# Attention stage: the dropped-chunk mask columns built on GpSimd instead of VectorE, with new handshakes for the chunk scores and the mask

A Trainium2 kernel in raw Bass, reviewed for correctness before it was run.

## The reference

~~~python
import numpy as np
import jax
import jax.numpy as jnp
def _softmax(x, axis=-1):
    return jax.nn.softmax(x, axis=axis)
def _gelu(x):
    return jax.nn.gelu(x, approximate=True)
def _silu(x):
    return jax.nn.silu(x)
def _sigmoid(x):
    return jax.nn.sigmoid(x)
def _layernorm(x, axis=-1, eps=1e-05):
    m = jnp.mean(x, axis=axis, keepdims=True)
    v = jnp.var(x, axis=axis, keepdims=True)
    return (x - m) / jnp.sqrt(v + eps)
def _scatter_add(tgt, idx, src, axis=0):
    return tgt.at[idx].add(src)
def _segment_sum(src, seg, n):
    return jax.ops.segment_sum(src, seg, n)
kernel_name = 'mk_sandwich_d2_jaxref_r8_62d920'
def setup_inputs(seed: int=0):
    np.random.seed(seed)
    _w = jnp.asarray
    def _L0_attn_setup():
        import math
        import jax, jax.numpy as jnp
        import numpy as np
        IN_F, OUT_F, HID = (512, 512, 512)
        WINDOW, STRIPES = (6, 3)
        def make_sparse_mask(n_in=IN_F, n_out=OUT_F, window=WINDOW, stripes=STRIPES):
            m = np.zeros((n_in, n_out), dtype=np.float32)
            stride = int(math.sqrt(n_in))
            for k in range(stripes):
                ps = stride * k
                for i in range(0, n_in, window):
                    m[ps + i:ps + i + window, i:i + window] = 1.0
            mb = m.astype(bool)
            return jnp.asarray((mb | mb.T).astype(np.float32))
        key = jax.random.key(seed)
        k1, k2, k3, k4 = jax.random.split(key, 4)
        scale = 1.0 / math.sqrt(IN_F)
        x = jax.random.normal(k1, (8, 96, IN_F), dtype=jnp.float32)
        w1 = jax.random.normal(k2, (HID, IN_F), dtype=jnp.float32) * scale
        w2 = jax.random.normal(k3, (OUT_F, HID), dtype=jnp.float32) * scale
        b2 = jax.random.normal(k4, (OUT_F,), dtype=jnp.float32) * scale
        return {'x': x, 'w1': w1, 'w2': w2, 'b2': b2, 'sparse_mask': make_sparse_mask()}
    _L0_attn_in = _L0_attn_setup()
    def _L0_ffn_setup():
        import jax, jax.numpy as jnp
        import numpy as np
        H = 512
        I = 1376
        R = 32
        NLEV = 16
        Q_ZERO = 7.5
        Q_STEP = 0.005
        LR_SCALE = 0.02
        def _qlinear(x, q, scale, A, Bm):
            w = (q.astype(jnp.float32) - Q_ZERO) * (scale * Q_STEP)[:, None]
            y = jnp.einsum('bsh,oh->bso', x, w)
            return y + LR_SCALE * (x @ A @ Bm)
        key = jax.random.key(seed)
        ks = jax.random.split(key, 13)
        B, S = (2, 256)
        inp = {'x': jax.random.normal(ks[0], (B, S, H), jnp.float32), 'gate_q': jax.random.randint(ks[1], (I, H), 0, NLEV, jnp.int32), 'gate_scale': jax.random.uniform(ks[2], (I,), jnp.float32), 'gate_A': jax.random.normal(ks[3], (H, R), jnp.float32), 'gate_B': jax.random.normal(ks[4], (R, I), jnp.float32), 'up_q': jax.random.randint(ks[5], (I, H), 0, NLEV, jnp.int32), 'up_scale': jax.random.uniform(ks[6], (I,), jnp.float32), 'up_A': jax.random.normal(ks[7], (H, R), jnp.float32), 'up_B': jax.random.normal(ks[8], (R, I), jnp.float32), 'down_q': jax.random.randint(ks[9], (H, I), 0, NLEV, jnp.int32), 'down_scale': jax.random.uniform(ks[10], (H,), jnp.float32), 'down_A': jax.random.normal(ks[11], (I, R), jnp.float32), 'down_B': jax.random.normal(ks[12], (R, H), jnp.float32)}
        return inp
    _L0_ffn_in = _L0_ffn_setup()
    def _L1_attn_setup():
        import jax, jax.numpy as jnp
        import numpy as np
        import math
        HIDDEN = 512
        N_HEADS = 32
        N_KV_HEADS = 8
        HEAD_DIM = HIDDEN // N_HEADS
        GROUPS = N_HEADS // N_KV_HEADS
        ROPE_THETA = 10000.0
        TOKEN_BUDGET = 128
        INIT_BUDGET = 128
        RECENT_BUDGET = 128
        CHUNK = 16
        B, S = (1, 256)
        def _rotate_half(x):
            x1, x2 = jnp.split(x, 2, axis=-1)
            return jnp.concatenate([-x2, x1], axis=-1)
        def _rope(seq_len, dtype):
            inv_freq = 1.0 / ROPE_THETA ** (jnp.arange(0, HEAD_DIM, 2, dtype=jnp.float32) / HEAD_DIM)
            freqs = jnp.arange(seq_len, dtype=jnp.float32)[:, None] * inv_freq[None, :]
            emb = jnp.concatenate([freqs, freqs], axis=-1)
            return (jnp.cos(emb).astype(dtype), jnp.sin(emb).astype(dtype))
        key = jax.random.key(seed)
        ks = jax.random.split(key, 5)
        sc = 0.02
        return {'hidden_states': jax.random.normal(ks[0], (B, S, HIDDEN), dtype=jnp.float32), 'wq': jax.random.normal(ks[1], (N_HEADS * HEAD_DIM, HIDDEN), dtype=jnp.float32) * sc, 'wk': jax.random.normal(ks[2], (N_KV_HEADS * HEAD_DIM, HIDDEN), dtype=jnp.float32) * sc, 'wv': jax.random.normal(ks[3], (N_KV_HEADS * HEAD_DIM, HIDDEN), dtype=jnp.float32) * sc, 'wo': jax.random.normal(ks[4], (HIDDEN, N_HEADS * HEAD_DIM), dtype=jnp.float32) * sc}
    _L1_attn_in = _L1_attn_setup()
    def _L1_ffn_setup():
        import jax, jax.numpy as jnp
        import numpy as np
        ALPHA = 32
        R = 16
        SCALING = ALPHA / R
        key = jax.random.key(seed)
        k1, k2, k3, k4 = jax.random.split(key, 4)
        B_, S, D = (4, 256, 512)
        H, r, O = (8, R, 512)
        x = jax.random.normal(k1, (B_, S, D), dtype=jnp.float32)
        A = jax.random.normal(k2, (H, r, D), dtype=jnp.float32) * 0.02
        Bm = jax.random.normal(k3, (H, O, r), dtype=jnp.float32) * 0.02
        Wr = jax.random.normal(k4, (H, D), dtype=jnp.float32) * 0.02
        br = jnp.zeros((H,), dtype=jnp.float32)
        return {'x': x, 'A': A, 'B': Bm, 'Wr': Wr, 'br': br}
    _L1_ffn_in = _L1_ffn_setup()
    _d = {'L0_attn_x': _L0_attn_in['x'], 'L0_attn_w1': _L0_attn_in['w1'], 'L0_attn_w2': _L0_attn_in['w2'], 'L0_attn_b2': _L0_attn_in['b2'], 'L0_attn_sparse_mask': _L0_attn_in['sparse_mask'], 'L0_ffn_gate_q': _L0_ffn_in['gate_q'], 'L0_ffn_gate_scale': _L0_ffn_in['gate_scale'], 'L0_ffn_gate_A': _L0_ffn_in['gate_A'], 'L0_ffn_gate_B': _L0_ffn_in['gate_B'], 'L0_ffn_up_q': _L0_ffn_in['up_q'], 'L0_ffn_up_scale': _L0_ffn_in['up_scale'], 'L0_ffn_up_A': _L0_ffn_in['up_A'], 'L0_ffn_up_B': _L0_ffn_in['up_B'], 'L0_ffn_down_q': _L0_ffn_in['down_q'], 'L0_ffn_down_scale': _L0_ffn_in['down_scale'], 'L0_ffn_down_A': _L0_ffn_in['down_A'], 'L0_ffn_down_B': _L0_ffn_in['down_B'], 'L1_attn_wq': _L1_attn_in['wq'], 'L1_attn_wk': _L1_attn_in['wk'], 'L1_attn_wv': _L1_attn_in['wv'], 'L1_attn_wo': _L1_attn_in['wo'], 'L1_ffn_A': _L1_ffn_in['A'], 'L1_ffn_B': _L1_ffn_in['B'], 'L1_ffn_Wr': _L1_ffn_in['Wr'], 'L1_ffn_br': _L1_ffn_in['br']}
    _x0 = _d['L0_attn_x']
    _d['L0_attn_x'] = jax.random.normal(jax.random.fold_in(jax.random.key(seed), 1), (2, 1024, 512), dtype=_x0.dtype)
    del _x0
    return _d
def reference(L0_attn_x, L0_attn_w1, L0_attn_w2, L0_attn_b2, L0_attn_sparse_mask, L0_ffn_gate_q, L0_ffn_gate_scale, L0_ffn_gate_A, L0_ffn_gate_B, L0_ffn_up_q, L0_ffn_up_scale, L0_ffn_up_A, L0_ffn_up_B, L0_ffn_down_q, L0_ffn_down_scale, L0_ffn_down_A, L0_ffn_down_B, L1_attn_wq, L1_attn_wk, L1_attn_wv, L1_attn_wo, L1_ffn_A, L1_ffn_B, L1_ffn_Wr, L1_ffn_br):
    def _L0_attn_ref(x, w1, w2, b2, sparse_mask):
        import math
        import jax, jax.numpy as jnp
        import numpy as np
        IN_F, OUT_F, HID = (512, 512, 512)
        WINDOW, STRIPES = (6, 3)
        def make_sparse_mask(n_in=IN_F, n_out=OUT_F, window=WINDOW, stripes=STRIPES):
            m = np.zeros((n_in, n_out), dtype=np.float32)
            stride = int(math.sqrt(n_in))
            for k in range(stripes):
                ps = stride * k
                for i in range(0, n_in, window):
                    m[ps + i:ps + i + window, i:i + window] = 1.0
            mb = m.astype(bool)
            return jnp.asarray((mb | mb.T).astype(np.float32))
        attn = jnp.einsum('ds,td->st', w1, w2) * sparse_mask
        y = jnp.einsum('bds,st->bdt', x, attn) + b2
        return jax.nn.gelu(y, approximate=False)
    def _L0_ffn_ref(x, gate_q, gate_scale, gate_A, gate_B, up_q, up_scale, up_A, up_B, down_q, down_scale, down_A, down_B):
        import jax, jax.numpy as jnp
        import numpy as np
        H = 512
        I = 1376
        R = 32
        NLEV = 16
        Q_ZERO = 7.5
        Q_STEP = 0.005
        LR_SCALE = 0.02
        def _qlinear(x, q, scale, A, Bm):
            w = (q.astype(jnp.float32) - Q_ZERO) * (scale * Q_STEP)[:, None]
            y = jnp.einsum('bsh,oh->bso', x, w)
            return y + LR_SCALE * (x @ A @ Bm)
        g = _qlinear(x, gate_q, gate_scale, gate_A, gate_B)
        u = _qlinear(x, up_q, up_scale, up_A, up_B)
        h = jax.nn.silu(g) * u
        return _qlinear(h, down_q, down_scale, down_A, down_B)
    def _L1_attn_ref(hidden_states, wq, wk, wv, wo):
        import jax, jax.numpy as jnp
        import numpy as np
        import math
        HIDDEN = 512
        N_HEADS = 32
        N_KV_HEADS = 8
        HEAD_DIM = HIDDEN // N_HEADS
        GROUPS = N_HEADS // N_KV_HEADS
        ROPE_THETA = 10000.0
        TOKEN_BUDGET = 128
        INIT_BUDGET = 128
        RECENT_BUDGET = 128
        CHUNK = 16
        B, S = (1, 256)
        def _rotate_half(x):
            x1, x2 = jnp.split(x, 2, axis=-1)
            return jnp.concatenate([-x2, x1], axis=-1)
        def _rope(seq_len, dtype):
            inv_freq = 1.0 / ROPE_THETA ** (jnp.arange(0, HEAD_DIM, 2, dtype=jnp.float32) / HEAD_DIM)
            freqs = jnp.arange(seq_len, dtype=jnp.float32)[:, None] * inv_freq[None, :]
            emb = jnp.concatenate([freqs, freqs], axis=-1)
            return (jnp.cos(emb).astype(dtype), jnp.sin(emb).astype(dtype))
        b, s, _ = hidden_states.shape
        dtype = hidden_states.dtype
        NEG = jnp.finfo(dtype).min
        q = (hidden_states @ wq.T).reshape(b, s, N_HEADS, HEAD_DIM).transpose(0, 2, 1, 3)
        k = (hidden_states @ wk.T).reshape(b, s, N_KV_HEADS, HEAD_DIM).transpose(0, 2, 1, 3)
        v = (hidden_states @ wv.T).reshape(b, s, N_KV_HEADS, HEAD_DIM).transpose(0, 2, 1, 3)
        cos, sin = _rope(s, dtype)
        q = q * cos[None, None] + _rotate_half(q) * sin[None, None]
        k = k * cos[None, None] + _rotate_half(k) * sin[None, None]
        k = jnp.repeat(k, GROUPS, axis=1)
        v = jnp.repeat(v, GROUPS, axis=1)
        scores = jnp.einsum('bhqd,bhkd->bhqk', q, k) / math.sqrt(HEAD_DIM)
        q_pos = jnp.arange(s)[:, None]
        k_pos = jnp.arange(s)[None, :]
        causal = k_pos <= q_pos
        masked = jnp.where(causal[None, None], scores, NEG)
        pad = -s % CHUNK
        padded = jnp.pad(masked, ((0, 0), (0, 0), (0, 0), (0, pad)), constant_values=NEG)
        n_chunks = (s + pad) // CHUNK
        chunk_max = padded.reshape(b, N_HEADS, s, n_chunks, CHUNK).max(axis=-1)
        k_top = min(max(3, TOKEN_BUDGET // CHUNK), n_chunks)
        _, topk_idx = jax.lax.top_k(chunk_max, k_top)
        chunk_mask = jnp.any(topk_idx[..., None] == jnp.arange(n_chunks), axis=-2)
        tok_mask = jnp.repeat(chunk_mask, CHUNK, axis=-1)[..., :s]
        init_mask = k_pos < INIT_BUDGET
        recent_mask = k_pos > q_pos - RECENT_BUDGET
        allowed = causal[None, None] & (tok_mask | init_mask[None, None] | recent_mask[None, None])
        final = jnp.where(allowed, scores, NEG)
        attn = jax.nn.softmax(final, axis=-1)
        out = jnp.einsum('bhqk,bhkd->bhqd', attn, v)
        out = out.transpose(0, 2, 1, 3).reshape(b, s, N_HEADS * HEAD_DIM)
        return out @ wo.T
    def _L1_ffn_ref(x, A, B, Wr, br):
        import jax, jax.numpy as jnp
        import numpy as np
        ALPHA = 32
        R = 16
        SCALING = ALPHA / R
        H = A.shape[0]
        router_logits = jnp.einsum('bsd,hd->bsh', x, Wr) + br
        scores = H * jax.nn.softmax(router_logits, axis=-1)
        low = jnp.einsum('bsd,hrd->bshr', x, A)
        out = jnp.einsum('bshr,hor,bsh->bso', low, B, scores)
        return SCALING * out
    x = L0_attn_x
    x = x + _layernorm(_L0_attn_ref(_layernorm(x, axis=-1), L0_attn_w1, L0_attn_w2, L0_attn_b2, L0_attn_sparse_mask), axis=-1)
    x = x + _layernorm(_L0_ffn_ref(_layernorm(x, axis=-1), L0_ffn_gate_q, L0_ffn_gate_scale, L0_ffn_gate_A, L0_ffn_gate_B, L0_ffn_up_q, L0_ffn_up_scale, L0_ffn_up_A, L0_ffn_up_B, L0_ffn_down_q, L0_ffn_down_scale, L0_ffn_down_A, L0_ffn_down_B), axis=-1)
    x = x + _layernorm(_L1_attn_ref(_layernorm(x, axis=-1), L1_attn_wq, L1_attn_wk, L1_attn_wv, L1_attn_wo), axis=-1)
    x = x + _layernorm(_L1_ffn_ref(_layernorm(x, axis=-1), L1_ffn_A, L1_ffn_B, L1_ffn_Wr, L1_ffn_br), axis=-1)
    return x
_drawn_inputs = setup_inputs
def setup_inputs(seed=0):
    import zlib
    import numpy as np
    out = dict(_drawn_inputs(seed))
    spreads = {'L1_ffn_br': (0.0, 0.1)}
    factors = {}
    for name, (base, spread) in spreads.items():
        noise = np.random.default_rng([zlib.crc32(name.encode()), seed]).standard_normal(out[name].shape)
        drawn = base * np.exp(spread * noise) if base else spread * noise
        out[name] = jnp.asarray(drawn.astype(out[name].dtype))
    for name, factor in factors.items():
        out[name] = (out[name] * factor).astype(out[name].dtype)
    return out
~~~

## The kernel before

This version passed the check below.

Parts that the change does not touch are left out, as marked.

~~~python
from contextlib import ExitStack
import numpy as np
import concourse.bass as bass
from concourse import mybir
F32 = mybir.dt.float32
BF16 = mybir.dt.bfloat16
F16 = mybir.dt.float16
I32 = mybir.dt.int32
ALU = mybir.AluOpType
ACT = mybir.ActivationFunctionType
AXX = mybir.AxisListType.X
ds = bass.ds
P = 128
BATCH, SEQ, D = 2, 1024, 512
TILES = BATCH * SEQ // P
SEQ_TILES = SEQ // P
DC = D // P
INNER = 1376
IT = (INNER + P - 1) // P
I_LAST = INNER - (IT - 1) * P
RANK = 32
Q_ZERO, Q_STEP, LR_SCALE = 7.5, 0.005, 0.02
HEADS, KV, HD = 32, 8, 16
GQ = HEADS // KV
CHUNK = 16
CPT = P // CHUNK
TOPK = 8
PARTS = 3
TERMS = 3
ROWS = TERMS * HD
MASK_AT = 64
LORA_H, LORA_R = 8, 16
EPS = 1e-5
NEG = -float(2.0 ** 100)
DROP = -60000.0
TAKEN = 3e38
QK = (HEADS + KV) * HD
QKV = QK + KV * HD
GROUPS = BATCH * KV
ST_TILE = (GQ + 1) * ROWS
ST_W = SEQ_TILES * ST_TILE
WIDE = 2 * ROWS
MASK_ROWS = (SEQ_TILES - 2) * CPT + 1
KROWS = MASK_AT + MASK_ROWS
X_AT = 0
CONST_AT = X_AT + TILES * D
REG = CONST_AT + 1152
SLOT = IT * D
UPQ_AT, DOWNQ_AT, GATEQ_AT = REG, REG + SLOT, REG + 2 * SLOT
WD_AT, HT_AT, WQKV_AT = DOWNQ_AT, UPQ_AT, GATEQ_AT
WU_AT = GATEQ_AT + 3 * DC * D
WG_AT = WU_AT + DC * INNER // 2
ATTN0_AT = WG_AT + DC * INNER // 2
GATE_LOW_AT = ATTN0_AT + DC * D
UP_LOW_AT = GATE_LOW_AT + INNER // 2
BOTH_A_AT = UP_LOW_AT + INNER // 2
WORK = BOTH_A_AT + DC * 2 * RANK
GATED_WORDS = 13312
DAT_AT = WORK + GATED_WORDS
DB_AT = DAT_AT + INNER
V_AT = REG
O_AT = V_AT + GROUPS * SEQ_TILES * 32
CWORK = O_AT + GROUPS * SEQ_TILES * GQ * HD
ARENA = 53100
class Count:
# ... lines 66 to 80 left out
    def wait_apart(self, eng, turnstile):
        self.wait(eng)
        eng.sem_inc(turnstile, 1)
class Mem:
    def __init__(self, nc, ctx):
        self.nc, self.ctx = nc, ctx
        self.arena = ctx.enter_context(nc.sbuf_tensor("arena", [P, ARENA], F32))
        self.banks = [ctx.enter_context(nc.psum_tensor(f"bank{i}", [P, 512], F32)) for i in range(8)]
# ... lines 89 to 95 left out
        self.ident_half = self.f16(c, P); c += P // 2
        self.chunk_before = self.f32(c, CPT); c += CPT
        self.chunk_own = self.f32(c, CPT); c += CPT
        self.cos = self.f32(c, SEQ_TILES * HD); c += SEQ_TILES * HD
        self.sin = self.f32(c, SEQ_TILES * HD); c += SEQ_TILES * HD
# ... lines 101 to 136 left out
    def sem(self, name):
        return self.ctx.enter_context(self.nc.semaphore(name))
def rstd_all(pool, m, seq, a=0, b=TILES):
# ... lines 140 to 146 left out
    seq.wait(pool)
    seq.mark(pool.tensor_tensor(out=scaled_mean, in0=mv[:, :, 0], in1=rstd, op=ALU.mult))
    seq.wait(pool)
    return pool.tensor_tensor(out=shift, in0=m.zero16[:, a:b], in1=scaled_mean, op=ALU.subtract)
# ... lines 151 to 158 left out
def branch_add(dve, m, seq, p, y, tile, last=False):
    x = m.x(tile)
    seq.mark(dve.scalar_tensor_tensor(out=m.ms[p], in0=m.mv[p][:, 0:1], scalar=-1.0, in1=m.rs[p],
                                      op0=ALU.mult, op1=ALU.mult))
    seq.mark(dve.scalar_tensor_tensor(out=x, in0=y, scalar=m.rs[p], in1=x, op0=ALU.mult, op1=ALU.add))
    seq.wait(dve)
    if last:
        return dve.tensor_scalar(out=x, in0=x, scalar1=m.ms[p], scalar2=None, op0=ALU.add)
    seq.mark(dve.tensor_scalar(out=x, in0=x, scalar1=m.ms[p], scalar2=None, op0=ALU.add))
    seq.wait_apart(dve, m.turnstile)
    seq.mark(dve.bn_stats(out=m.stats_x[p], in_=x))
# ... lines 170 to 173 left out
BRANCH_ADD_STEPS = 5
def low_factor(m, at):
    return m.f16(at, INNER)[0:TRIPLE, :]
TRIPLE = 3 * RANK
H_UNIT = 16.0
LOW_LOADS = 11
def load_gated_weights(sp, m, dram, GB, UB, down_scale):
# ... lines 181 to 186 left out
    sp.dma_start(m.scales, dram["scales"]).then_inc(m.low_in, 16)
    sp.dma_start(down_scale, dram["down_scale"].unsqueeze(0).to_broadcast([P, D])).then_inc(m.low_in, 16)
def setup_and_sparse(nc, m, s, dram):
    W2T, W1, MASK = (m.f32(GATEQ_AT + k * DC * D, DC * D) for k in range(3))
    attn0 = m.f32(ATTN0_AT, DC * D)
    B_ROWS, Y = 65, 4
# ... lines 193 to 197 left out
    GB, UB = take(INNER)[0:TRIPLE, :], take(INNER)[0:TRIPLE, :]
    gate_rest, up_rest = take(INNER)[0:TRIPLE, :], take(INNER)[0:TRIPLE, :]
    down_scale = take(D)
    WU, WG = m.f16(WU_AT, DC * INNER), m.f16(WG_AT, DC * INNER)
# ... lines 202 to 215 left out
    with nc.Block() as block:
# ... lines 217 to 238 left out
        def _(pool):
# ... lines 240 to 254 left out
            pool.tensor_copy(m.sin, cst[:, 4 * P:5 * P])
            pool.tensor_copy(m.chunk_before, cst[:, 5 * P:5 * P + CPT])
            pool.tensor_copy(m.chunk_own, cst[:, 5 * P + CPT:5 * P + 2 * CPT])
            for first, end in ((0, 4), (4, TILES)):
                pool.wait_ge(x_stats, end)
# ... lines 260 to 316 left out
        def _(act):
            act.sem_inc(gelu_ready, 2)
            def normed(k, p):
                act.activation(xn[p], m.x(k), ACT.Identity, bias=m.shift[:, ds(k, 1)],
# ... lines 321 to 357 left out
        def _(dve):
            dve.sem_inc(added, Y)
            def x_statistics(c):
                dve.wait_ge(x_in[c], 16)
# ... lines 362 to 366 left out
            def widen_down(i):
# ... lines 368 to 370 left out
                dve.scalar_tensor_tensor(out=m.f32(at, D), in0=m.i32(at, D), scalar=-Q_ZERO, in1=down_scale,
                                         op0=ALU.add, op1=ALU.mult)
            x_statistics(0)
            dve.wait_ge(b2_in, 48)
# ... lines 375 to 384 left out
            for sc in range(DC):
                dve.wait_ge(raw_ready, sc + 1)
                dve.tensor_tensor(out=attn0[:, sc * D:(sc + 1) * D], in0=m.banks[4 + sc][:, :],
                                  in1=MASK[:, sc * D:(sc + 1) * D], op=ALU.mult).then_inc(attn0_ready, 1)
            for c in range(1, 4):
                x_statistics(c)
            for u in range(TILES // 2):
# ... lines 392 to 394 left out
                if u == 2:
                    dve.wait_ge(m.low_in, 16 * LOW_LOADS)
                    for k, unit in ((0, 1.0), (1, 1.0 / H_UNIT)):
                        dve.tensor_scalar(out=m.scales[:, k * IT:(k + 1) * IT], in0=m.scales[:, k * IT:(k + 1) * IT],
                                          scalar1=Q_STEP * unit, scalar2=None, op0=ALU.mult)
                    dve.tensor_scalar(out=down_scale, in0=down_scale, scalar1=Q_STEP * H_UNIT, scalar2=None, op0=ALU.mult).then_inc(scaled, 1)
                if u == 3:
                    dve.wait_ge(scaled, 1)
# ... lines 403 to 408 left out
def gated(nc, m, s, dram):
    G = 4
    W = [m.f16(at, DC * INNER) for at in (WG_AT, WU_AT)]
# ... lines 412 to 429 left out
    HALF = 2 * IT
# ... lines 431 to 440 left out
    with nc.Block() as block:
# ... lines 442 to 445 left out
        def _(pe):
# ... lines 447 to 473 left out
            def down(g, t):
                pe.wait_ge(added, g * G + (t + 1))
                for i in range(IT):
                    r = rows(i)
                    h_high, h_rest = halves_of(HT_AT, i)
                    w_high, w_rest = halves_of(WD_AT, i)
                    for n, (left, right) in enumerate(((h_high, w_high), (h_high, w_rest), (h_rest, w_high))):
                        last = pe.matmul(m.banks[6 + t % 2][:, :], left[0:r, t * P:(t + 1) * P], right[0:r, :],
                                         start=i == 0 and n == 0, stop=i == IT - 1 and n == 2)
                last.then_inc(down_ready, 1)
# ... lines 484 to 512 left out
        def _(act):
# ... lines 514 to 532 left out
            def group(g, last_group):
# ... lines 534 to 548 left out
                if not last_group:
                    for t in range(G):
                        keep(g + 1, t)
                    keep_t(g + 1)
            act.sem_inc(xT_ready, 2)
            act.sem_inc(h_high_ready, 1)
            for i in range(IT):
                act.wait_ge(wd_summed, i + 1)
# ... lines 557 to 565 left out
        def _(dve):
            dve.sem_inc(combined, 2)
            dve.sem_inc(h_ready, 1)
            dve.sem_inc(h_rest_ready, 2)
            dve.sem_inc(added, 2)
            def x_parts(g, seq):
                cut = lambda x, t: x.rearrange("p (c n) -> p c n", c=DC)[:, :, t * P:(t + 1) * P]
# ... lines 573 to 590 left out
            def group(g, last_group):
                for i in range(IT):
                    r = rows(i)
                    for k, out in enumerate((gate[i % 2], up)):
# ... lines 595 to 599 left out
                        dve.scalar_tensor_tensor(out=out[0:r, :], in0=m.banks[k][0:r, :], scalar=m.scales[0:r, k * IT + i:k * IT + i + 1],
                                                 in1=low_sum[k][0:r, :], op0=ALU.mult, op1=ALU.add).then_inc(combined, 1)
                    dve.wait_ge(silu_ready, g * IT + (i + 1))
                    dve.wait_ge(combined, g * HALF + 2 * i + 4)
                    dve.wait_ge(h_rest_ready, g * IT + (i + 1))
                    dve.tensor_tensor(out=h[i % 2][0:r, :], in0=up[0:r, :],
                                      in1=silu[i % 2][0:r, :], op=ALU.mult).then_inc(h_ready, 1)
                    if i > 0:
                        part_h(g, i - 1)
# ... lines 609 to 655 left out
def project(nc, m, s, dram):
    W = m.f32(WQKV_AT, DC * QKV)
# ... lines 658 to 675 left out
    def q_of(ap, n):
        return heads(ap[:, 0:HEADS * HD]).unsqueeze(2).to_broadcast([P, HEADS, n, HD])
    def k_of(ap, n):
        return heads(ap[:, HEADS * HD:QK]).unsqueeze(2).to_broadcast([P, KV, n, HD])
    with nc.Block() as block:
        @block.sync
# ... lines 682 to 721 left out
        def _(act):
# ... lines 723 to 736 left out
            def cut(i, b):
# ... lines 738 to 742 left out
                act.activation(slots(q_rows[b])[:, :, 0:2, :], q_of(part[b][0], 2), ACT.Copy).then_inc(high_rows_ready, 1)
            act.sem_inc(v_ready, 2)
            act.wait_ge(rstd_ready, 1)
            act.wait_ge(v_blank, 1)
# ... lines 747 to 764 left out
        def _(pool):
# ... lines 766 to 768 left out
            rstd_all(pool, m, pool_seq).then_inc(rstd_ready, 1)
            pool.sem_inc(rotated_ready, 2)
            for b in range(2):
                pool.sem_inc(rows_out[b], 32)
            pool_seq.settle()
            with pool.Fori(0, SEQ_TILES) as i:
                for b in range(2):
                    sin = m.sin.rearrange("p (t d) -> p t d", d=HD)[:, ds(i, 1), :]
                    pool.wait_ge(rotated_ready, i * 2 + b + 1)
                    pool.wait_ge(raw_ready, i * 2 + b + 1)
                    pool.sem_inc(m.turnstile, 1)
                    h = HD // 2
                    for lo, hi in ((0, h), (h, 0)):
                        last = pool.tensor_tensor(out=heads(spun[b])[:, :, lo:lo + h], in0=heads(raw[b])[:, :, hi:hi + h],
                                                  in1=sin[:, :, lo:lo + h].to_broadcast([P, QK // HD, h]), op=ALU.mult)
                    last.then_inc(spun_ready, 1)
        @block.vector
        def _(dve):
            dve.wait_ge(rows_in, 16)
            for k in range(2):
                dve.memset(m.key_aug[k][32:MASK_AT, :], 0.0)
                dve.tensor_copy(m.key_aug[k][MASK_AT:KROWS, :], key_rows[MASK_AT:KROWS, :])
            with dve.Fori(0, SEQ_TILES) as i:
                dve_seq.enter(i, 4)
                cos = m.cos.rearrange("p (t d) -> p t d", d=HD)[:, ds(i, 1), :]
                for b in range(2):
                    k = i * 2 + b
                    dve.wait_ge(raw_ready, k + 1)
                    dve_seq.mark(dve.tensor_tensor(out=heads(rotated[b]), in0=heads(raw[b]),
                                                   in1=cos.to_broadcast([P, QK // HD, HD]), op=ALU.mult))
                    dve_seq.wait(dve)
                    dve.wait_ge(spun_ready, k + 1)
                    dve.tensor_tensor(out=rotated[b], in0=rotated[b], in1=spun[b], op=ALU.add).then_inc(rotated_ready, 1)
                for b in range(2):
                    k = i * 2 + b
                    high, low = part[b]
                    dve.wait_ge(high_ready, k + 1)
                    dve_seq.mark(dve.tensor_tensor(out=low, in0=rotated[b], in1=high, op=ALU.subtract))
                    dve.wait_ge(rows_out[b], i * 32 + 32)
                    q, kk = slots(q_rows[b]), slots(k_rows[b])
                    dve.tensor_copy(kk[:, :, 0:3:2, :], k_of(high, 2))
                    dve_seq.wait(dve)
                    dve.tensor_copy(kk[:, :, 1:2, :], k_of(low, 1))
                    dve.tensor_copy(q[:, :, 2:3, :], q_of(low, 1)).then_inc(rows_ready, 1)
            dve_seq.leave(SEQ_TILES)
def attention(nc, m, s, dram):
    take = m.taker(CWORK, WOT_AT)
    spare = m.taker(LWORK, WO_PARTS_AT)
    N = GQ * P
    CLOSES = 3
    BURST, PROBS = 3, 9
    ORDER = [7, 0, 4, 3, 6, 1, 5, 2]
    query_aug = [take(N, F16) for _ in ORDER]
    chunk_diag = [take(N, BF16) for _ in ORDER]
    staged = [take(SEQ_TILES * (GQ + 1) * WIDE, F16) for _ in range(2)]
    v_staged = [spare(SEQ_TILES * 32) for _ in range(2)]
    probs = [take(N) for _ in range(PROBS)]
    W_all = [take(MASK_AT + GQ * (MASK_ROWS + 1), F16) for _ in range(SEQ_TILES)]
    W = [w[:, MASK_AT:MASK_AT + GQ * (MASK_ROWS + 1)] for w in W_all]
    cmax = [take(GQ * 64) for _ in range(2)]
    left = [take(GQ * 64) for _ in range(2)]
    top = [take(GQ * TOPK) for _ in range(4)]
    own = [spare(GQ * CPT) for _ in range(4)]
    own_dropped = [take(GQ) for _ in range(4)]
    ot_pair = [spare(2 * P) for _ in range(SEQ_TILES // 2)]
    inverse = [take(4 * GQ) for _ in range(CLOSES)]
    o_staged = [spare(SEQ_TILES * GQ * HD) for _ in range(2)]
    neg_one = take(GQ)
    key_aug = m.key_aug
    score_bank, back_bank, turn_bank, sums_bank = m.banks[0:4], m.banks[4:6], m.banks[6], m.banks[7]
    AHEAD = len(score_bank)
    staged_in, v_in, stored = ([s(f"d_{name}{p}") for p in range(2)] for name in ("staged", "v_in", "stored"))
    top_turned, top_kept = s("d_top_turned"), s("d_top_kept")
    scored, reduced = s("d_scored"), s("d_reduced")
    mask_ready, minus_ready = s("d_mask"), s("d_minus")
    mask_turned, mask_kept = s("d_mask_turned"), s("d_mask_kept")
    masked_scored, probs_ready, summed = s("d_masked_scored"), s("d_probs"), s("d_summed")
    ot_ready = s("d_ot")
    w_blank, top_ready, own_ready, diag_ready = s("d_w_blank"), s("d_top"), s("d_own"), s("d_diag")
    wo_parted = s("d_wo_parted")
    gaps_blank = [s(f"d_gaps_blank{p}") for p in range(2)]
    dve_seq = Count(s("d_dve_seq"))
    back_at = [sum(i + 1 for i in ORDER[:n]) for n in range(SEQ_TILES + 1)]
    score_at = back_at
    drops_at = [sum(i >= 2 for i in ORDER[:n]) for n in range(SEQ_TILES)]
    SC, BK, TT = score_at[-1], back_at[-1], SEQ_TILES + 2
    def pieces(i, m):
        L = (i + 1) * P
        return [(h, max(m * N - h * L, 0), min((m + 1) * N - h * L, L)) for h in range(GQ) if h * L < (m + 1) * N and (h + 1) * L > m * N]
    def last_bank(i, h):
        return ((h + 1) * (i + 1) * P - 1) // N
    RING = SC + CLOSES
    assert BK % PROBS == 0 and BK % 2 == 0
    PAIR = 2 * SEQ_TILES
    class Step:
        def __init__(self, t, k):
            self.g, self.at, self.k, self.p = t * 2 + k // SEQ_TILES, k % SEQ_TILES, k, k // SEQ_TILES % 2
            self.i = ORDER[self.at]
            self.n, self.q = t * PAIR + k, t + k // PAIR
            self.exists = not isinstance(t, int) or 0 <= t * PAIR + k < GROUPS * SEQ_TILES
            self.slot = k % SEQ_TILES
    def closing(t, u):
        first = {0: 4, 1: 3, 2: 3}.get(u % 4)
        steps = [Step(t, k) for k in range(2 * (u - first), 2 * (u - 2))] if first else []
        return [st for st in steps if st.exists], Step(t, 2 * u).g, u % 4
    def is_first(g):
        return isinstance(g, int) and g == 0
    def ring_of_score(st, number):
        closes = 0 if is_first(st.g) else min((st.at + 1) // 2, CLOSES) - CLOSES
        return st.g * RING + (score_at[st.at] + number + closes)
    def ring_of_close(g, place):
        last = isinstance(g, int) and g == GROUPS
        return g * RING + ((0 if last else score_at[2 * place + 1]) + place - CLOSES)
    def bank_of_score(st, number):
        return ring_of_score(st, number) % AHEAD
    def closed_bank(g, place):
        return ring_of_close(g, place) % AHEAD
    def stages(t, u):
        return [[st for st in (Step(t, 2 * (u - n)), Step(t, 2 * (u - n) + 1)) if st.exists] for n in (0, 1, 2, 3, -1)]
    def schedule(t, u):
        front, mid, back, end, after = stages(t, u)
        scores = [("score", st, m) for st in front for m in range(st.i + 1)]
        tiles = [(st, j) for st in back for j in range(st.i + 1)]
        backs = [(n / (len(tiles) + 1.5), ("masked", *tile)) for n, tile in enumerate(tiles)]
        for first in range(0, len(tiles), BURST):
            at = min((first + BURST + 1.7) / (len(tiles) + 1.5), 0.985)
            backs.append((at, ("burst", tiles[first:first + BURST], 0)))
        backs += [(0.05, ("sums", st, 0)) for st in end[1:]]
        if closing(t, u)[0]:
            scores.insert(front[0].i + 1 if front else 0, ("close", None, 0))
        ahead, choice = 1, 1.6
        at, starts = 0.0, []
        for kind, st, n in scores:
            starts.append(at)
            if kind == "score":
                at += 0.65
                if n == st.i:
                    at += choice if st.i >= 2 else 0.2
            else:
                at += 0.5
        places = [(starts[max(n - ahead, 0)] / at if front else 0.99, x) for n, x in enumerate(scores)]
        places += backs
        places += [(f, ("turn_q", st, 0)) for f, st in zip((0.05, 0.25), after)]
        places += [(f, ("turn_mask", st, 0)) for f, st in zip((0.4, 0.8), mid)]
        if front and front[0].at == 4 and Step(t, 2 * u + 4).exists:
            places += [(f, ("turn_k", Step(t, 2 * u + 4), half)) for f, half in ((0.55, 0), (0.9, 1))]
        return [x for _, x in sorted(places, key=lambda x: x[0])]
# ... lines 916 to 921 left out
    with nc.Block() as block:
# ... lines 923 to 948 left out
        def _(pe):
            def turn_q(st):
# ... lines 951 to 957 left out
                last.then_inc(top_turned, 1)
            def turn_k(g, p, q, half, first, masks=None):
                if not first:
                    pe.wait_ge(top_kept, g * TT + half)
                if masks is not None:
                    pe.wait_ge(mask_kept, masks)
                if half == 0:
# ... lines 965 to 969 left out
            def turn_mask(st, last_q, next_k):
# ... lines 971 to 976 left out
                pe.wait_ge(minus_ready, st.n + 1)
                pe.wait_ge(mask_ready, st.n + 1)
                for h in range(GQ):
                    at = h * (MASK_ROWS + 1)
# ... lines 981 to 996 left out
            def masked_score(st, j):
# ... lines 998 to 1007 left out
                elif extra:
                    pe.wait_ge(diag_ready, st.g * (SEQ_TILES - 2) + (drops_at[st.at] + 1))
                    last = pe.matmul(bank[:, :], m.own_chunk, chunk_diag[st.slot], start=False, stop=True)
                last.then_inc(masked_scored, 1)
# ... lines 1012 to 1034 left out
            def body(t, u):
                for stage, st, n in schedule(t, u):
# ... lines 1037 to 1040 left out
                    elif stage == "turn_mask":
                        k_turned = u % 4 == 2 and st.k % 2 and Step(t, 2 * u + 4).exists
                        turn_mask(st, Step(t, 2 * u + 3), Step(t, 2 * u + 4) if k_turned else None)
                    elif stage == "score":
                        score(st, n)
# ... lines 1046 to 1059 left out
        def _(act):
            act.sem_inc(probs_ready, 2)
            def keep_k(g, p, half):
                act.wait_ge(top_turned, g * TT + (half + 1))
# ... lines 1064 to 1090 left out
            for half in range(2):
                keep_k(0, 0, half)
            for k in range(2):
                keep_q(Step(0, k))
            over_units(body)
        @block.vector
        def _(dve):
            dve.memset(staged[0].rearrange("p (v r) -> p v r", r=WIDE)[:, :, ROWS:WIDE], 0.0).then_inc(gaps_blank[0], 1)
            dve.sem_inc(reduced, AHEAD)
            dve.wait_ge(w_blank, 1)
            def finish(t, u):
                steps, g, place = closing(t, u)
                n, inv = len(steps), inverse[place]
                dve.wait_ge(scored, ring_of_close(g, place) + 1)
                x = score_bank[closed_bank(g, place)][:, 0:n * P].rearrange("p (h c) -> p h c", h=n * GQ)
                dve_seq.mark(dve.reciprocal(inv[:, 0:n * GQ].unsqueeze(2), x[:, :, HD:HD + 1]))
                if place == 0:
                    dve.wait_ge(stored[steps[0].p], steps[0].q * 16 + 16)
                dve_seq.wait(dve)
                for n, st in enumerate(steps):
                    at = st.i * GQ * HD
                    last = dve.tensor_tensor(out=o_staged[st.p][:, at:at + GQ * HD].rearrange("p (h d) -> p h d", h=GQ),
                                             in0=x[:, n * GQ:(n + 1) * GQ, 0:HD],
                                             in1=inv[:, n * GQ:(n + 1) * GQ].unsqueeze(2).to_broadcast([P, GQ, HD]), op=ALU.mult)
                last.then_inc(reduced, 1)
            def choose(front):
                p, p4 = front.k % 2, front.k % 4
                i = front.i
                n = (i + 1) * CPT
                cm, lf, tp = cmax[p], left[p], top[p4]
                if not (isinstance(front.n, int) and front.n < 4):
                    dve.wait_ge(minus_ready, front.n - 3)
                chunks = lambda x, h: x[:, h * n:(h + 1) * n]
                def reduce(number):
                    per = N // CHUNK
                    dve.wait_ge(scored, ring_of_score(front, number) + 1)
                    dve.tensor_reduce(out=cm[:, number * per:(number + 1) * per],
                                      in_=score_bank[bank_of_score(front, number)][:, :].rearrange("p (c d) -> p c d", d=CHUNK),
                                      axis=AXX, op=ALU.max).then_inc(reduced, 1)
                def peak(number):
                    per = GQ // (i + 1)
                    dve.wait_ge(scored, ring_of_score(front, number) + 1)
                    dve.tensor_reduce(out=tp.rearrange("p (h c) -> p h c", h=GQ)[:, number * per:(number + 1) * per, 0:1],
                                      in_=score_bank[bank_of_score(front, number)][:, :].rearrange("p (h d) -> p h d", h=per),
                                      axis=AXX, op=ALU.max).then_inc(reduced, 1)
                def best(h):
                    dve.wait_ge(reduced, ring_of_score(front, last_bank(i, h) + 1) + AHEAD)
                    dve.sem_inc(m.turnstile, 1)
                    dve_seq.mark(dve.max(out=tp[:, h * TOPK:(h + 1) * TOPK], in_=chunks(cm, h)))
                def drop(h):
                    dve_seq.mark(dve.match_replace(out=chunks(lf, h), in_to_replace=tp[:, h * TOPK:(h + 1) * TOPK],
                                                   in_values=chunks(cm, h), imm_value=TAKEN))
                if i < 2:
                    for number in range(i + 1):
                        peak(number)
                    dve.wait_ge(reduced, ring_of_score(front, i + 1) + AHEAD)
                    dve.sem_inc(top_ready, 1)
                    dve.sem_inc(mask_ready, 1)
                    return
                for number in range(i + 1):
                    reduce(number)
                    for h in range(GQ):
                        if last_bank(i, h) == number - 1:
                            best(h)
                for h in range(GQ):
                    if last_bank(i, h) == i:
                        best(h)
                dve_seq.wait(dve)
                dve.sem_inc(top_ready, 1)
                for h in range(GQ):
                    drop(h)
                dve_seq.wait(dve)
                w = W[i].rearrange("p (h r) -> p h r", h=GQ)
                lh = lf[:, 0:GQ * n].rearrange("p (h c) -> p h c", h=GQ)
                near = lh[:, :, (i - 1) * CPT:i * CPT]
                wide = lambda c: c.unsqueeze(1).to_broadcast([P, GQ, CPT])
                own3 = own[p4].rearrange("p (h c) -> p h c", h=GQ)
                dve_seq.mark(dve.scalar_tensor_tensor(out=own3, in0=near, scalar=1e38, in1=wide(m.chunk_own),
                                                      op0=ALU.is_lt, op1=ALU.mult))
                c = (i - 2) * CPT
                if i >= 3:
                    dve.tensor_scalar(out=w[:, :, 0:c], in0=lh[:, :, CPT:CPT + c], scalar1=1e38, scalar2=DROP,
                                      op0=ALU.is_lt, op1=ALU.mult)
                dve_seq.wait(dve)
                if not (isinstance(front.n, int) and front.n < 4):
                    dve.wait_ge(minus_ready, front.n - 2)
                dve.tensor_reduce(out=own_dropped[p4].unsqueeze(2), in_=own3, axis=AXX, op=ALU.add).then_inc(own_ready, 1)
                dve.scalar_tensor_tensor(out=w[:, :, c:c + CPT], in0=near, scalar=1e38, in1=wide(m.chunk_before),
                                         op0=ALU.is_lt, op1=ALU.mult).then_inc(mask_ready, 1)
            def body(t, u):
                front = stages(t, u)[0]
                for st in front[:1]:
                    choose(st)
                if closing(t, u)[0]:
                    finish(t, u)
                for st in front[1:]:
                    choose(st)
            over_units(body)
        @block.gpsimd
        def _(pool):
            for i in range(SEQ_TILES):
                pool.memset(W_all[i], 0.0)
            pool.memset(neg_one, -1.0).then_inc(w_blank, 1)
            pool.memset(staged[1].rearrange("p (v r) -> p v r", r=WIDE)[:, :, ROWS:WIDE], 0.0).then_inc(gaps_blank[1], 1)
            pool.sem_inc(summed, PROBS)
            for p in range(2):
                pool.sem_inc(stored[p], 16)
            pool.wait_ge(w_blank, 1)
            def mask_parts(st):
                p4 = st.k % 4
                pool.wait_ge(top_ready, st.n + 1)
                w = W[st.i].rearrange("p (h r) -> p h r", h=GQ)
                tp = top[p4].rearrange("p (h c) -> p h c", h=GQ)
                pool.tensor_tensor(out=w[:, :, MASK_ROWS - 1:MASK_ROWS], in0=tp[:, :, 0:1], in1=neg_one.unsqueeze(2),
                                   op=ALU.mult).then_inc(minus_ready, 1)
                if st.i >= 2:
                    pool.wait_ge(own_ready, st.g * (SEQ_TILES - 2) + (drops_at[st.at] + 1))
                    pool.sem_inc(m.turnstile, 1)
                    for h in range(GQ):
                        last = pool.tensor_scalar(out=chunk_diag[st.slot][:, h * P:(h + 1) * P], in0=m.ident_bf,
                                                  scalar1=own_dropped[p4][:, h:h + 1], scalar2=NEG, op0=ALU.mult, op1=ALU.mult)
                    last.then_inc(diag_ready, 1)
            def body(t, u):
                for st in stages(t, u)[0]:
                    mask_parts(st)
            over_units(body)
            wo, wo_high, wo_rest = output_weights(m)
            pool.wait_ge(m.last_in, 16 * LAST_LOADS)
            pool.tensor_scalar(out=wo, in0=wo, scalar1=WO_UNIT, scalar2=None, op0=ALU.mult).then_inc(wo_parted, 1)
            pool.wait_ge(wo_parted, 1)
            pool.tensor_copy(wo_high, wo).then_inc(wo_parted, 1)
            pool.wait_ge(wo_parted, 2)
            pool.tensor_tensor(out=wo_rest, in0=wo, in1=wo_high, op=ALU.subtract).then_inc(wo_parted, 1)
            pool.wait_ge(wo_parted, 3)
def load_last_weights(sp, m, dram):
    sp.dma_start(m.f32(WOT_AT, DC * D), dram["woT"]).then_inc(m.last_in, 16)
    sp.dma_start(m.f32(LOWW_AT, DC * LOW_N), dram["low_w"]).then_inc(m.last_in, 16)
    sp.dma_start(m.f32(LBT_AT, D), dram["lora_BT"]).then_inc(m.last_in, 16)
    sp.dma_start(m.f32(BR_AT, LORA_H)[0:1, :], dram["br"].rearrange("(a h) -> a h", a=1)).then_inc(m.last_in, 16)
LAST_LOADS = 4
LOW_N = LORA_H * LORA_R + LORA_H
WOT_AT = 38400
LOWW_AT = WOT_AT + DC * D
LBT_AT = LOWW_AT + DC * LOW_N
BR_AT = LBT_AT + D
LWORK = BR_AT + 16
WO_PARTS_AT = ARENA - SEQ - DC * D
WO_UNIT = 64.0
def output_weights(m):
    n = DC * D
    return m.f32(WOT_AT, n), m.f16(WO_PARTS_AT, n), m.f16(WO_PARTS_AT + n // 2, n)
def output_and_routed(nc, m, s, dram):
    (_, wo_high, wo_rest), low_w = output_weights(m), m.f32(LOWW_AT, DC * LOW_N)
    LR = LORA_H * LORA_R
    take = m.taker(LWORK, WO_PARTS_AT)
    two = lambda n: [take(n) for _ in range(2)]
    o_tile, yn = two(D), two(D)
    o_high, o_rest = ([take(D, F16) for _ in range(2)] for _ in range(2))
    eps_y = take(1)
    xn, xT, zn = two(D), two(D), two(D)
    ls, lsT, e, score = two(P), two(P), two(LORA_H), two(LORA_H)
    peak, total, share = two(1), two(1), two(1)
    ones, br_rows = take(P), take(LORA_H)
    stats, mv, var, mean, rstd, shift = ({c: two(n) for c in "yxz"} for n in (6, 2, 1, 1, 1, 1))
    o_all = m.f32(O_AT, GROUPS * SEQ_TILES * GQ * HD).rearrange("p (b k t c) -> p b k t c", b=BATCH, k=KV, t=SEQ_TILES)
    o_bank, x_bank, y_bank, low_bank, ls_bank, z_bank = m.banks[0], m.banks[1], m.banks[2:4], m.banks[4:6], m.banks[6], m.banks[7]
    gathered, o_turned = [s(f"e_gathered{b}") for b in range(2)], s("e_o_turned")
    o_high_ready, o_rest_ready = s("e_o_high"), s("e_o_rest")
    made = {c: s(f"e_made_{c}") for c in "yz"}
    stats_ready, rstd_ready, normal_ready = ({c: s(f"e_{n}_{c}") for c in "yxz"} for n in ("stats", "rstd", "normal"))
    x_turned, xT_ready, low_made = s("e_x_turned"), s("e_xT"), s("e_low_made")
    peak_ready, e_ready, ls_ready, ls_turned, lsT_ready = s("e_peak"), s("e_e"), s("e_ls"), s("e_ls_turned"), s("e_lsT")
    ones_ready, added, stored = s("e_ones"), s("e_added"), s("e_stored")
    dve_seq, pool_seq = Count(s("e_dve_seq")), Count(s("e_pool_seq"))
    branch_scale = float(LORA_H * 2)
    LAG_X, LAG_NORMED, LAG_LOW, LAG_LS, LAG_Z = 1, 1, 2, 3, 4
# ... lines 1267 to 1270 left out
    with nc.Block() as block:
# ... lines 1272 to 1389 left out
        def _(dve):
# ... lines 1391 to 1404 left out
            def shares(k):
# ... lines 1406 to 1408 left out
                dve_seq.wait(dve)
                dve_seq.mark(dve.tensor_scalar(out=score[p], in0=e[p], scalar1=share[p], scalar2=branch_scale, op0=ALU.mult, op1=ALU.mult))
                dve_seq.wait(dve)
                dve.tensor_tensor(out=ls[p].rearrange("p (h r) -> p h r", h=LORA_H), in0=low_bank[p][:, 0:LR].rearrange("p (h r) -> p h r", h=LORA_H),
                                  in1=score[p].unsqueeze(2).to_broadcast([P, LORA_H, LORA_R]), op=ALU.mult).then_inc(ls_ready, 1)
            keep_o_rest(0)
            for k in rounds():
# ... lines 1416 to 1432 left out
        def _(pool):
            def root(c, k):
# ... lines 1435 to 1439 left out
                pool_seq.wait(pool)
                pool_seq.mark(pool.tensor_tensor(out=mean[c][p], in0=mv[c][p][:, 0:1], in1=rstd[c][p], op=ALU.mult))
                pool_seq.wait(pool)
                pool.tensor_tensor(out=shift[c][p], in0=m.zero16[:, 0:1], in1=mean[c][p], op=ALU.subtract).then_inc(rstd_ready[c], 1)
# ... lines 1444 to 1467 left out
def shape_constants():
    c = np.zeros((P, 6 * P), np.float32)
    row, col = np.arange(P)[:, None], np.arange(P)[None, :]
    c[:, 0:P] = row == col
    c[:, P:2 * P] = np.where(col > row, np.float32(NEG), np.float32(0))
    c[:, 2 * P:3 * P] = (row // CHUNK == col // CHUNK) & (col <= row)
    inv = np.float32(1.0) / np.float32(10000.0) ** (np.arange(0, HD, 2, dtype=np.float32) / np.float32(HD))
    freq = np.arange(SEQ, dtype=np.float32)[:, None] * inv[None, :].astype(np.float32)
    emb = np.concatenate([freq, freq], 1).astype(np.float32)
    sin = np.sin(emb).astype(np.float32)
# ... lines 1478 to 1480 left out
    c[:, 4 * P:5 * P] = lay(sin)
    ch = np.arange(CPT)[None, :]
    c[:, 5 * P:5 * P + CPT] = np.where(ch < row // CHUNK, np.float32(DROP), np.float32(0))
    c[:, 5 * P + CPT:5 * P + 2 * CPT] = ch == row // CHUNK
    k = np.zeros((MASK_ROWS, SEQ), np.float32)
    for j in range(1, SEQ_TILES - 1):
        for ch in range(CPT):
            k[(j - 1) * CPT + ch, j * P + ch * CHUNK:j * P + (ch + 1) * CHUNK] = 1
    k[MASK_ROWS - 1:, :] = 1
    return c, k
_NAMES = {"x": "L0_attn_x", "w1": "L0_attn_w1", "b2": "L0_attn_b2", "mask": "L0_attn_sparse_mask",
# ... lines 1492 to 1508 left out
def kernel(**inputs):
# ... lines 1510 to 1518 left out
    dram = {n: nc.dram_tensor(f"in_{n}", a.shape, mybir.dt.from_np(a.dtype), kind="ExternalInput").ap()
            for n, a in arrays.items()}
    dram["rows"] = nc.dram_tensor("qk_rows", (GROUPS, P, ST_W), F16).ap()
    dram["out"] = nc.dram_tensor("out", (BATCH * SEQ, D), F32, kind="ExternalOutput").ap()
# ... lines 1523 to 1526 left out
~~~

## The change

VectorE is the busy engine of the attention stage, so the two writes that fill the chunk-drop columns of `W[i]` move to GpSimd's `mask_parts`. VectorE now stops after `match_replace` and signals `left_ready`. GpSimd compares `left` against 1e38, multiplies by `chunk_before` through a small scratch tile, and raises `mask_ready` itself. VectorE waits on `mask_ready` two steps back before it overwrites `left[p]`, and tiles 0 and 1, which drop no chunks, get their `mask_ready` from a plain increment on GpSimd.

~~~diff
--- before.py
+++ after.py
@@ -829,8 +829,9 @@
     left = [take(GQ * 64) for _ in range(2)]
     top = [take(GQ * TOPK) for _ in range(4)]
     own = [spare(GQ * CPT) for _ in range(4)]
     own_dropped = [take(GQ) for _ in range(4)]
+    before_dropped = spare(GQ * CPT)
     ot_pair = [spare(2 * P) for _ in range(SEQ_TILES // 2)]
     inverse = [take(4 * GQ) for _ in range(CLOSES)]
     o_staged = [spare(SEQ_TILES * GQ * HD) for _ in range(2)]
     neg_one = take(GQ)
@@ -844,8 +845,9 @@
     mask_turned, mask_kept = s("d_mask_turned"), s("d_mask_kept")
     masked_scored, probs_ready, summed = s("d_masked_scored"), s("d_probs"), s("d_summed")
     ot_ready = s("d_ot")
     w_blank, top_ready, own_ready, diag_ready = s("d_w_blank"), s("d_top"), s("d_own"), s("d_diag")
+    left_ready, before_ready = s("d_left"), s("d_before")
     wo_parted = s("d_wo_parted")
     gaps_blank = [s(f"d_gaps_blank{p}") for p in range(2)]
     dve_seq = Count(s("d_dve_seq"))
     back_at = [sum(i + 1 for i in ORDER[:n]) for n in range(SEQ_TILES + 1)]
@@ -1144,9 +1146,8 @@
                     for number in range(i + 1):
                         peak(number)
                     dve.wait_ge(reduced, ring_of_score(front, i + 1) + AHEAD)
                     dve.sem_inc(top_ready, 1)
-                    dve.sem_inc(mask_ready, 1)
                     return
                 for number in range(i + 1):
                     reduce(number)
                     for h in range(GQ):
@@ -1156,28 +1157,24 @@
                     if last_bank(i, h) == i:
                         best(h)
                 dve_seq.wait(dve)
                 dve.sem_inc(top_ready, 1)
+                if front.n >= 2:
+                    dve.wait_ge(mask_ready, front.n - 1)
                 for h in range(GQ):
                     drop(h)
                 dve_seq.wait(dve)
-                w = W[i].rearrange("p (h r) -> p h r", h=GQ)
+                dve.sem_inc(left_ready, 1)
                 lh = lf[:, 0:GQ * n].rearrange("p (h c) -> p h c", h=GQ)
                 near = lh[:, :, (i - 1) * CPT:i * CPT]
                 wide = lambda c: c.unsqueeze(1).to_broadcast([P, GQ, CPT])
                 own3 = own[p4].rearrange("p (h c) -> p h c", h=GQ)
                 dve_seq.mark(dve.scalar_tensor_tensor(out=own3, in0=near, scalar=1e38, in1=wide(m.chunk_own),
                                                       op0=ALU.is_lt, op1=ALU.mult))
-                c = (i - 2) * CPT
-                if i >= 3:
-                    dve.tensor_scalar(out=w[:, :, 0:c], in0=lh[:, :, CPT:CPT + c], scalar1=1e38, scalar2=DROP,
-                                      op0=ALU.is_lt, op1=ALU.mult)
                 dve_seq.wait(dve)
                 if not (isinstance(front.n, int) and front.n < 4):
                     dve.wait_ge(minus_ready, front.n - 2)
                 dve.tensor_reduce(out=own_dropped[p4].unsqueeze(2), in_=own3, axis=AXX, op=ALU.add).then_inc(own_ready, 1)
-                dve.scalar_tensor_tensor(out=w[:, :, c:c + CPT], in0=near, scalar=1e38, in1=wide(m.chunk_before),
-                                         op0=ALU.is_lt, op1=ALU.mult).then_inc(mask_ready, 1)
             def body(t, u):
                 front = stages(t, u)[0]
                 for st in front[:1]:
                     choose(st)
@@ -1202,9 +1199,23 @@
                 w = W[st.i].rearrange("p (h r) -> p h r", h=GQ)
                 tp = top[p4].rearrange("p (h c) -> p h c", h=GQ)
                 pool.tensor_tensor(out=w[:, :, MASK_ROWS - 1:MASK_ROWS], in0=tp[:, :, 0:1], in1=neg_one.unsqueeze(2),
                                    op=ALU.mult).then_inc(minus_ready, 1)
+                if st.i < 2:
+                    pool.sem_inc(mask_ready, 1)
                 if st.i >= 2:
+                    n, c = (st.i + 1) * CPT, (st.i - 2) * CPT
+                    lh = left[st.k % 2][:, 0:GQ * n].rearrange("p (h c) -> p h c", h=GQ)
+                    before3 = before_dropped.rearrange("p (h c) -> p h c", h=GQ)
+                    pool.wait_ge(left_ready, st.g * (SEQ_TILES - 2) + (drops_at[st.at] + 1))
+                    pool.tensor_scalar(out=before3, in0=lh[:, :, c + CPT:c + 2 * CPT], scalar1=1e38, scalar2=None,
+                                       op0=ALU.is_lt).then_inc(before_ready, 1)
+                    if st.i >= 3:
+                        pool.tensor_scalar(out=w[:, :, 0:c], in0=lh[:, :, CPT:CPT + c], scalar1=1e38, scalar2=DROP,
+                                           op0=ALU.is_lt, op1=ALU.mult)
+                    pool.wait_ge(before_ready, st.g * (SEQ_TILES - 2) + (drops_at[st.at] + 1))
+                    pool.tensor_tensor(out=w[:, :, c:c + CPT], in0=before3, in1=m.chunk_before.unsqueeze(1).to_broadcast([P, GQ, CPT]),
+                                       op=ALU.mult).then_inc(mask_ready, 1)
                     pool.wait_ge(own_ready, st.g * (SEQ_TILES - 2) + (drops_at[st.at] + 1))
                     pool.sem_inc(m.turnstile, 1)
                     for h in range(GQ):
                         last = pool.tensor_scalar(out=chunk_diag[st.slot][:, h * P:(h + 1) * P], in0=m.ident_bf,
~~~

## The check

The check is the build for the chip, then a run in the instruction-level simulator with its race detector on. The run must end, and the outputs must be finite and agree with the reference within bounds. The ways it can end:

A. it passes
B. a data race: two accesses to the same memory (SBUF, PSUM or DRAM) that nothing orders, a PSUM bank conflict among them
C. a semaphore race: a wait that different increments can meet, or an increment or clear that is not ordered with a wait and can change what the wait sees
D. deadlock or hang: instructions wait on each other for ever, whether the build finds the cycle, the simulator stops, or the run times out
E. NaN or inf turns up in an output or on the way
F. wrong values: finite, but they differ from the reference by more than the check allows
G. a read of memory that was never written or still holds another tile's data, or an access out of bounds
H. the build refuses the kernel: no space, an operand or instruction that the hardware rules do not allow, or a check of the builder such as low-precision accumulation
I. the chip stops the program with an error

## The review, before the run

**`mask_ready`, the semaphore with a new owner.** GpSimd now makes every increment, in two ways. Tiles with `i >= 2` attach it to an engine instruction: `op=ALU.mult).then_inc(mask_ready, 1)`. Tiles 0 and 1 use a bare `pool.sem_inc(mask_ready, 1)`, straight after the `minus_ready` multiply and with no wait on GpSimd's own work. The Trainium skill's PSUM page says that a sequencer-only increment can fire while earlier engine work is still in flight.

With `ORDER = [7, 0, 4, 3, 6, 1, 5, 2]`, step 0 is tile 7 and step 1 is tile 0.
- Step 0 issues the mask multiply, then waits for `own_ready`, then issues four diagonal writes.
- Step 1 waits for `top_ready` >= 2, issues the minus multiply, then runs the bare increment.

Nothing GpSimd waits for in between depends on step 0's mask multiply having completed. VectorE's `own_ready` and second `top_ready` do not wait on it. PE turns step 0's mask only one unit later.

So `pe.wait_ge(mask_ready, st.n + 1)` with value 1, and VectorE's `dve.wait_ge(mask_ready, front.n - 1)` with value 1 at step 2, can be met by either increment. The pair recurs at positions 4 and 5 (tiles 6 and 1) in every group.

The old code did not have this. VectorE passed `dve.wait_ge(reduced, ring_of_score(front, i + 1) + AHEAD)` before its bare increments, and that wait implied that the earlier mask write had completed. PE's extra wait on `minus_ready` >= 1 does not help, because step 0's minus multiply precedes its mask writes. In simulated time the right increment very probably comes first, so values should be right. The ordering is not proven.

**`before_dropped`.** There is one scratch buffer. The read after write is covered by `before_ready`. The next step's write after the previous step's read rests on GpSimd program order alone. Step 3's `left_ready` follows a VectorE wait for `mask_ready` >= 2, which covers steps 0 and 1 and not step 2. FIFO order may make this physically harmless, but a strict detector could report it. It would appear later than the `mask_ready` ambiguity.

**`front.n >= 2`.** In a hardware loop `front.n` would be symbolic. The neighbouring tests all guard with `isinstance(front.n, int)`, and this one does not. If the comparison gives a truthy object, the wait is emitted as wanted. If it raises, the build stops.

**Checked and found safe**
- `left[p]`: VectorE waits for `n-1` mask increments, meaning steps 0 to `n-2`, before reusing the parity. Both GpSimd reads precede the attached increment, apart from the ambiguity above.
- `left_ready` and `before_ready`: one increment per tile with `i >= 2`, six per group. The wait `st.g * 6 + drops_at + 1` matches.
- `W[i]` across groups: PE's turn of the old mask precedes the later scores. VectorE waits on those scores and then releases `top_ready` to GpSimd.
- `w[:, :, 0:c]` carries no semaphore, but the later mask multiply on the same engine completes after it. The old VectorE code relied on the same order.
- `top[p4]` and `own_dropped[p4]`: the `minus_ready` guards are unchanged and still cover four steps.
- Indices: `c + CPT` to `c + 2*CPT` equals the old `near`. For tile 7 the mask ends at column 48, and the minus column is 48. No overlap.
- Numerics: the 0/1 test times `chunk_before` gives the same 0 or -60000 in fp16.
- Space: `spare` runs from 41520 to 50028 words, and the allocations total about 2,700 with the extra 32.
- Deadlock: GpSimd's step `n-2` needs only VectorE increments from step `n-2` or earlier, so the new wait closes no cycle.

The place that deserves the least trust is the bare `pool.sem_inc(mask_ready, 1)` for tiles 0 and 1.

Chances: A 28%, B 17%, C 35%, D 2%, E 1%, F 1%, G 1%, H 14%, I 1%.

Forecast: C.

## The result

The version failed with a semaphore race.

~~~text
SemaphoreRace: PE (I-3699) waits for semaphore $190 d_mask >= 1, which can be met by Pool (I-18600) (incremented it to 1) and also by Pool (I-18609) (incremented it to 2): on hardware the wait may pass after either.
~~~

## The repair

A later version passed the same check. Against the failing version:

~~~diff
--- before.py
+++ after.py
@@ -824,19 +824,19 @@
     v_staged = [spare(SEQ_TILES * 32) for _ in range(2)]
     probs = [take(N) for _ in range(PROBS)]
     W_all = [take(MASK_AT + GQ * (MASK_ROWS + 1), F16) for _ in range(SEQ_TILES)]
     W = [w[:, MASK_AT:MASK_AT + GQ * (MASK_ROWS + 1)] for w in W_all]
     cmax = [take(GQ * 64) for _ in range(2)]
     left = [take(GQ * 64) for _ in range(2)]
     top = [take(GQ * TOPK) for _ in range(4)]
     own = [spare(GQ * CPT) for _ in range(4)]
     own_dropped = [take(GQ) for _ in range(4)]
-    before_dropped = spare(GQ * CPT)
+    before_dropped = [spare(GQ * CPT) for _ in range(4)]
     ot_pair = [spare(2 * P) for _ in range(SEQ_TILES // 2)]
     inverse = [take(4 * GQ) for _ in range(CLOSES)]
     o_staged = [spare(SEQ_TILES * GQ * HD) for _ in range(2)]
     neg_one = take(GQ)
     key_aug = m.key_aug
     score_bank, back_bank, turn_bank, sums_bank = m.banks[0:4], m.banks[4:6], m.banks[6], m.banks[7]
     AHEAD = len(score_bank)
     staged_in, v_in, stored = ([s(f"d_{name}{p}") for p in range(2)] for name in ("staged", "v_in", "stored"))
     top_turned, top_kept = s("d_top_turned"), s("d_top_kept")
@@ -1195,23 +1195,25 @@
             pool.wait_ge(w_blank, 1)
             def mask_parts(st):
                 p4 = st.k % 4
                 pool.wait_ge(top_ready, st.n + 1)
                 w = W[st.i].rearrange("p (h r) -> p h r", h=GQ)
                 tp = top[p4].rearrange("p (h c) -> p h c", h=GQ)
                 pool.tensor_tensor(out=w[:, :, MASK_ROWS - 1:MASK_ROWS], in0=tp[:, :, 0:1], in1=neg_one.unsqueeze(2),
                                    op=ALU.mult).then_inc(minus_ready, 1)
                 if st.i < 2:
+                    if st.n > 0:
+                        pool.wait_ge(mask_ready, st.n)
                     pool.sem_inc(mask_ready, 1)
                 if st.i >= 2:
                     n, c = (st.i + 1) * CPT, (st.i - 2) * CPT
                     lh = left[st.k % 2][:, 0:GQ * n].rearrange("p (h c) -> p h c", h=GQ)
-                    before3 = before_dropped.rearrange("p (h c) -> p h c", h=GQ)
+                    before3 = before_dropped[p4].rearrange("p (h c) -> p h c", h=GQ)
                     pool.wait_ge(left_ready, st.g * (SEQ_TILES - 2) + (drops_at[st.at] + 1))
                     pool.tensor_scalar(out=before3, in0=lh[:, :, c + CPT:c + 2 * CPT], scalar1=1e38, scalar2=None,
                                        op0=ALU.is_lt).then_inc(before_ready, 1)
                     if st.i >= 3:
                         pool.tensor_scalar(out=w[:, :, 0:c], in0=lh[:, :, CPT:CPT + c], scalar1=1e38, scalar2=DROP,
                                            op0=ALU.is_lt, op1=ALU.mult)
                     pool.wait_ge(before_ready, st.g * (SEQ_TILES - 2) + (drops_at[st.at] + 1))
                     pool.tensor_tensor(out=w[:, :, c:c + CPT], in0=before3, in1=m.chunk_before.unsqueeze(1).to_broadcast([P, GQ, CPT]),
                                        op=ALU.mult).then_inc(mask_ready, 1)
~~~

## Which parts matter

Each of these was run through the same check:

- only the part of the repair at lines 1204 to 1204 (from `pool.sem_inc(mask_ready, 1)`) of the failing version: failed with a data race ("RaceCondition: Single-core race (core 0) / WRITE(arena) without proper synchronization with prior op READ(arena) which is Pool instruction #171, but this WRITE is only synchronized with Pool instructions through #169. / Prior Instruction I-18617 :  PL TensorTensor wait:S[d_before]>=2 out=[dt.float16@arena_set+69488:[[106200, 128], [50, 4], [1, 8]]] in=[dt.float32@arena_set+42160:[[53100, 128], [1, 32]], dt.float32@arena_set+8832:[[53100, 128], [0, 4], [1, 8]]] op=AluOpType.mult  update:S[d_mask]++1")
- only the part of the repair at lines 1208 to 1208 (from `before3 = before_dropped.rearrange("p (h c) -> p h c", h=GQ)`) of the failing version: was refused by the build ("ValueError: Input dims and shape must have the same length. input_dims = [["p"], ["h", "c"]], input_shape = [32] /   line 1227, in _: over_units(body) /   line 920, in over_units: body(0, u)")
- the repair without its part at lines 833 to 833 (from `before_dropped = spare(GQ * CPT)`) of the failing version: was refused by the build ("ValueError: Input dims and shape must have the same length. input_dims = [["p"], ["h", "c"]], input_shape = [32] /   line 1229, in _: over_units(body) /   line 920, in over_units: body(0, u)")
- the repair without its part at lines 1204 to 1204 (from `pool.sem_inc(mask_ready, 1)`) of the failing version: failed with a semaphore race, as before

## Why

**Cause.** `mask_ready` now has all its increments on GpSimd, in two forms. Tiles with `i >= 2` attach it to an instruction: `op=ALU.mult).then_inc(mask_ready, 1)`. Tiles 0 and 1 use a bare `pool.sem_inc(mask_ready, 1)`, and nothing before it waits for the previous tile's mask multiply.

`ORDER = [7, 0, 4, 3, 6, 1, 5, 2]` puts tile 7 at step 0 and tile 0 at step 1. In code order:
- The first increment is step 0's mask multiply.
- GpSimd then waits for `own_ready` and issues four diagonal writes.
- In step 1 it waits for `top_ready` and issues the minus multiply.
- The second increment is the bare one.

Both waits are for VectorE signals, and neither VectorE signal depends on step 0's mask multiply having finished. So the two increments are unordered.

PE's `pe.wait_ge(mask_ready, st.n + 1)` is `>= 1` for step 0. That is the reported wait, met by the increment "to 1" and also by the one "to 2". VectorE's new `dve.wait_ge(mask_ready, front.n - 1)` has the same weakness at step 2, where it too is `>= 1`. The tool did not get as far as naming it.

Before the change, the bare increment sat on VectorE behind `dve.wait_ge(reduced, ring_of_score(front, i + 1) + AHEAD)`. That wait was for a later instruction on the same in-order engine, so the earlier mask write was covered.

**The repair.** The wait `pool.wait_ge(mask_ready, st.n)` before the bare increment holds it back until all `st.n` earlier increments have landed. At step 1 that means `>= 1`, so value 1 can come only from the multiply. This orders the events and does not merely quiet the tool. The repair without this wait failed with the same semaphore race.

**A second fault behind the first.** With only that wait added, the run failed with a data race on `before_dropped`.
- The prior read waits for `d_before >= 2`, which is the second tile with `i >= 2`: step 2, tile 4.
- Its float32 input is at word 42160. `LWORK` is 41520, `v_staged` takes 512 and `own` takes 128, so the next allocation is the single `before_dropped`.
- The next write to it in code order is step 3's compare. Before the `left_ready` that this compare waits for, VectorE waits for `mask_ready >= 2`, which covers steps 0 and 1 and not step 2's multiply.
- GpSimd has waited for step 2's compare through `before_ready`. That fits "through #169" if the compare, the tile's other mask write and the multiply are #169 to #171.

The change to four buffers indexed by `p4` removes this. A buffer returns four steps later, and the `mask_ready >= n - 1` wait behind `left_ready` then covers step `n - 4`. The declaration and the `before_dropped[p4]` line belong together: the build refused the `before_dropped[p4]` line without the new declaration in two runs, and the new declaration without that line was not run.

No part of the repair is idle. The wait cures the reported fault, and the buffers cure the one behind it.

**Not settled.** By the same count two buffers would be enough, because step `n - 2` is also covered (not run). Attaching the bare increment to the minus multiply instead was not run. The message does not identify the racing write; it is inferred from code order.

## On a chip

The semaphore race could do harm: the Trainium skill's PSUM page says semaphore operations run on the sequencer, which waits only for earlier instructions to be dispatched, so the bare increment could release PE before step 0's mask columns are in `W[7]`, or VectorE before `left[0]` has been read. No hardware run is shown, and in the simulation the multiply's increment came first. The data race behind it is probably harmless, because by the skill's GPSIMD page each core works through its own 16 partitions of successive instructions in turn; that is an inference.

## The review in hindsight

The forecast was right. The deciding step was to notice that `mask_ready` was raised in two forms, and then to walk `ORDER` and ask what GpSimd waits for between step 0's multiply and step 1's bare `pool.sem_inc(mask_ready, 1)`. The comparison with the old `reduced` wait showed which ordering the move had dropped.

The review also named the second fault: "Step 3's `left_ready` follows a VectorE wait for `mask_ready` >= 2, which covers steps 0 and 1 and not step 2". It predicted that this would appear after the semaphore ambiguity, and the run with only the wait confirmed both points.

Two weights went to endings that did not come first. Having argued that the data race would be reported later, it still left 17% on B as the first failure. It left 14% on a refused build, largely for `if front.n >= 2:`, and the failing version was built and reached the simulator.

## What to carry to other kernels

When work moves to another engine, list every increment of each semaphore that moves with it, and check what orders a bare `sem_inc` after the attached increment before it. An implied order, such as a wait for a later instruction on the old engine, does not move with the code. For a new scratch buffer, take the wait that precedes its next write and count which step's read that wait covers. After one race is fixed, run again, since the first report can hide another.
